# A change to a kernel

A Trainium2 kernel in Tile for eight cores. Each change is traced through the code before it is run; then its result is given, and at the end why.

## The inputs

From the reference program:

~~~python
kernel_name = 'mk_decoder_preln_d1_seqx_r4_e17f54'
~~~

The reference program's inputs, by name, type and shape, before any split over the cores:

~~~text
x: bfloat16 [4, 512, 512]
ctx_2048: bfloat16 [4, 512, 512]
L0_attn_wq: bfloat16 [512, 2048]
L0_attn_wk: bfloat16 [512, 512]
L0_attn_wv: bfloat16 [512, 512]
L0_attn_wo: bfloat16 [2048, 512]
L0_ffn_Wg: bfloat16 [512, 8]
L0_ffn_W1: bfloat16 [8, 512, 704]
L0_ffn_W3: bfloat16 [8, 512, 704]
L0_ffn_W2: bfloat16 [8, 704, 512]
L0_ffn_sw1: bfloat16 [512, 704]
L0_ffn_sw3: bfloat16 [512, 704]
L0_ffn_sw2: bfloat16 [704, 512]
~~~

## The kernel

This version passes the check below.

~~~python
import numpy as np
import ml_dtypes
import concourse.bass as bass
from concourse import mybir
from concourse.masks import make_identity
from concourse.replica_groups import get_cc_xor_peer_info
from concourse.libnrt import logical_to_physical_core_id, get_dma_mask_from_physical, CoreAddress
F32 = mybir.dt.float32
BF = mybir.dt.bfloat16
I32 = mybir.dt.int32
U32 = mybir.dt.uint32
AF = mybir.ActivationFunctionType
ALU = mybir.AluOpType
AX = mybir.AxisListType
POOL = mybir.EngineType.Pool
SPLIT = 2.0 ** 20
SUBN = 1.5 * 2.0 ** 14
GRP = [list(range(8))]
PAIR = [[0, 1], [2, 3], [4, 5], [6, 7]]
MT = [128, 128, 128, 128, 96, 96]
MO = [0, 128, 256, 384, 512, 608]
def input_shard_spec():
    b = ("core_a", "core_b")
    a = ("core_a", "core_b", "hbm")
    return {
        "x": (b, None, None),
        "ctx_2048": (b, None, None),
        "L0_attn_wq": (None, "hbm"),
        "L0_attn_wk": (None, "hbm"),
        "L0_attn_wv": (None, "hbm"),
        "L0_attn_wo": ("hbm", None),
        "L0_ffn_W1": (a, None, None),
        "L0_ffn_W3": (a, None, None),
        "L0_ffn_W2": (a, None, None),
    }
def _rope_table():
    pos = np.arange(512, dtype=np.float32)
    fr = (10000.0 ** (-np.arange(0, 64, 2, dtype=np.float32) / 64)).astype(np.float32)
    th = np.outer(fr, pos).astype(np.float32)
    cs = np.stack([np.cos(th), np.sin(th)], 1)
    return np.tile(cs, (4, 1, 1)).astype(ml_dtypes.bfloat16)
def kernel(tc, ins, outs):
    nc = tc.nc
    V, S, G, T, SP = nc.vector, nc.scalar, nc.gpsimd, nc.tensor, nc.sync
    pid = nc.partition_id(engines=[mybir.EngineType.DVE])
    par = pid % 2
    with (
        tc.sbuf_pool(name="cst", bufs=1) as cst,
        tc.sbuf_pool(name="big", bufs=1) as big,
        tc.sbuf_pool(name="wrk", bufs=2) as wrk,
        tc.sbuf_pool(name="sml", bufs=4) as sml,
        tc.psum_pool(name="psA", bufs=2) as psA,
        tc.psum_pool(name="psB", bufs=2) as psB,
        tc.psum_pool(name="psC", bufs=2) as psC,
        tc.tile_pool(name="drm", bufs=1, space=bass.MemoryType.DRAM) as drm,
    ):
        xt = big.tile([128, 4, 512], BF, name="xt")
        xsrc = ins["x"][0].rearrange("(n p) d -> p n d", p=128)
        for t in range(4):
            SP.dma_start(out=xt[:, t], in_=xsrc[:, t])
        wk = big.tile([128, 4, 256], BF, name="wk")
        SP.dma_start(out=wk[:], in_=ins["L0_attn_wk"].rearrange("(n p) d -> p n d", p=128))
        cs = cst.tile([128, 2, 512], BF, name="cs")
        SP.dma_start(out=cs[:], in_=nc.inline_tensor(_rope_table(), name="ropetab")[:])
        wq = big.tile([128, 4, 1024], BF, name="wq", tag="wqsel")
        wqs = ins["L0_attn_wq"].rearrange("(n p) d -> p n d", p=128)
        for t in range(4):
            SP.dma_start(out=wq[:, t], in_=wqs[:, t])
        wv = big.tile([128, 4, 256], BF, name="wv")
        SP.dma_start(out=wv[:], in_=ins["L0_attn_wv"].rearrange("(n p) d -> p n d", p=128))
        cx = big.tile([128, 4, 512], BF, name="cx")
        SP.dma_start(out=cx[:], in_=ins["ctx_2048"][0].rearrange("(n p) d -> p n d", p=128))
        wo = big.tile([128, 8, 512], BF, name="wo")
        SP.dma_start(out=wo[:], in_=ins["L0_attn_wo"].rearrange("(n p) d -> p n d", p=128))
        wg = cst.tile([128, 4, 16], BF, name="wg")
        SP.dma_start(out=wg[:, :, 0:8], in_=ins["L0_ffn_Wg"].rearrange("(n p) d -> p n d", p=128))
        def load_ffn(nm, a1, a3, a2):
            w1 = big.tile([128, 4, 704], BF, name=nm + "1")
            SP.dma_start(out=w1[:], in_=a1.rearrange("(n p) d -> p n d", p=128))
            w3 = big.tile([128, 4, 704], BF, name=nm + "3")
            SP.dma_start(out=w3[:], in_=a3.rearrange("(n p) d -> p n d", p=128))
            w2 = big.tile([128, 6, 512], BF, name=nm + "2")
            SP.dma_start(out=w2[:, 0:4], in_=a2[0:512].rearrange("(n p) d -> p n d", p=128))
            SP.dma_start(out=w2[0:96, 4:6], in_=a2[512:704].rearrange("(n p) d -> p n d", p=96))
            return w1, w3, w2
        sw = load_ffn("sw", ins["L0_ffn_sw1"], ins["L0_ffn_sw3"], ins["L0_ffn_sw2"])
        ew = load_ffn("ew", ins["L0_ffn_W1"][0], ins["L0_ffn_W3"][0], ins["L0_ffn_W2"][0])
        ones = cst.tile([128, 512], BF, name="ones")
        V.memset(ones[:], 1.0)
        wrm = psC.tile([128, 512], F32, name="mm")
        for _ in range(13):
            T.matmul(wrm[:], lhsT=ones[:, 0:128], rhs=ones[:], start=True, stop=True)
        V.memset(wg[:, :, 8:9], 1.0 / 512.0)
        ident = cst.tile([128, 128], BF, name="ident")
        make_identity(nc, ident[:])
        identf = cst.tile([128, 128], F32, name="identf")
        iot8 = cst.tile([128, 8], F32, name="iot8")
        G.iota(iot8[:], pattern=[[1, 8]], base=0, channel_multiplier=0, allow_small_or_imprecise_dtypes=True)
        own1 = cst.tile([128, 1], F32, name="own1")
        V.tensor_copy(own1[:], iot8[:, bass.ds(par, 1)])
        own0 = cst.tile([128, 1], F32, name="own0")
        V.tensor_scalar(own0[:], own1[:], -1.0, 1.0, ALU.mult, ALU.add)
        vx = big.tile([128, 4, 4, 65], BF, name="vx")
        def rsqrt(y, var, n, eps=1e-5):
            vh = sml.tile([128, n], F32, name="vh%d" % n)
            V.tensor_scalar(vh[:], var, eps, 0.5, ALU.add, ALU.mult)
            V.tensor_scalar(y.bitcast(I32), vh[:].bitcast(I32), -0.5, float(0x5F3759DF - (1 << 22)), ALU.mult, ALU.add)
            for _ in range(2):
                t = sml.tile([128, n], F32, name="nt%d" % n)
                if n == 1:
                    V.scalar_tensor_tensor(t[:], y, vh[:], y, ALU.mult, ALU.mult)
                else:
                    V.tensor_tensor(t[:], y, y, ALU.mult)
                    V.tensor_tensor(t[:], t[:], vh[:], ALU.mult)
                V.scalar_tensor_tensor(y, t[:], 1.5, y, ALU.subtract, ALU.mult)
            return vh
        def ln_stats(src):
            st = sml.tile([128, 6], F32, name="st")
            V.bn_stats(st[:], src)
            mv = sml.tile([128, 2], F32, name="mv")
            V.bn_aggr(mv[:], st[:])
            return mv
        def transpose4(src, dst, d2=None):
            tp = psC.tile([128, 4, 128], BF, name="mm")
            for k in range(4):
                T.transpose(tp[:, k], src[:, k * 128:(k + 1) * 128], ident[:])
            S.copy(dst[:, 0:2], tp[:, 0:2])
            V.tensor_copy(dst[:, 2:4], tp[:, 2:4])
        def e4m3_round(q, d, a, b):
            V.scalar_tensor_tensor(d[:, a:b], q[:, a:b], SPLIT, q[:, a:b], ALU.mult, ALU.subtract)
            V.scalar_tensor_tensor(q[:, a:b], q[:, a:b], SPLIT, d[:, a:b], ALU.mult, ALU.subtract)
            V.tensor_scalar(q[:, a:b], q[:, a:b], SUBN, SUBN, ALU.add, ALU.subtract)
        xnT = big.tile([128, 4, 512], BF, name="xnT")
        mv4 = cst.tile([128, 4, 2], F32, name="mv4")
        for t in range(4):
            st = sml.tile([128, 6], F32, name="st")
            V.bn_stats(st[:], xt[:, t])
            V.bn_aggr(mv4[:, t], st[:])
        rs4 = cst.tile([128, 4], F32, name="rs4")
        rsqrt(rs4[:], mv4[:, :, 1], 4)
        nb4 = cst.tile([128, 4], F32, name="nb4")
        V.scalar_tensor_tensor(nb4[:], mv4[:, :, 0], -1.0, rs4[:], ALU.mult, ALU.mult)
        for t in range(4):
            xn = wrk.tile([128, 512], BF, name="xn")
            if t % 2 == 0:
                V.tensor_scalar(xn[:], xt[:, t], mv4[:, t, 0:1], rs4[:, t:t + 1], ALU.subtract, ALU.mult)
            else:
                S.activation(xn[:], xt[:, t], AF.Identity, bias=nb4[:, t:t + 1], scale=rs4[:, t:t + 1])
            transpose4(xn[:], xnT[:, :, t * 128:(t + 1) * 128])
        def proj_rope(lhs, outA, outB):
            ps = psA.tile([128, 2, 512], F32, name="big")
            for hf in range(2):
                for k in range(4):
                    T.matmul(ps[:, hf], lhsT=lhs(k, hf), rhs=xnT[:, k], start=(k == 0), stop=(k == 3))
            ab = wrk.tile([128, 2, 512], BF, name="ab")
            S.copy(ab[:], ps[:])
            c = wrk.tile([128, 2, 512], BF, name="rc")
            s = wrk.tile([128, 2, 512], BF, name="rsn")
            V.tensor_mul(c[:], ab[:], cs[:, 0:1].to_broadcast([128, 2, 512]))
            V.tensor_mul(s[:], ab[:], cs[:, 1:2].to_broadcast([128, 2, 512]))
            V.tensor_sub(outA, c[:, 0], s[:, 1])
            V.tensor_add(outB, c[:, 1], s[:, 0])
        kAB = big.tile([128, 2, 512], BF, name="kAB")
        wkp = big.tile([128, 4, 2, 128], BF, name="wkp")
        wk5 = wk[:].rearrange("p k (g h d) -> p k g h d", g=4, h=2)
        for h in range(2):
            G.tensor_copy(wkp[:, :, h].rearrange("p k (g d) -> p k g d", g=4), wk5[:, :, :, h])
        proj_rope(lambda k, hf: wkp[:, k, hf], kAB[:, 0], kAB[:, 1])
        qAB = big.tile([128, 2, 4, 512], BF, name="qAB")
        wqp = big.tile([128, 4, 8, 128], BF, name="wqp", tag="wqx")
        for k in range(4):
            (G.tensor_copy, V.tensor_copy, G.tensor_copy, S.copy)[k](
                wqp[:, k].rearrange("p c (g d) -> p c g d", g=4), wq[:, k].rearrange("p (g c d) -> p c g d", g=4, c=8))
        for j in range(4):
            proj_rope(lambda k, hf, j=j: wqp[:, k, 2 * j + hf], qAB[:, 0, j], qAB[:, 1, j])
        G.memset(vx[:, :, :, 64:65], 1.0)
        for t in range(4):
            ps = psC.tile([128, 256], F32, name="mm")
            for k in range(4):
                T.matmul(ps[:], lhsT=xnT[:, k, t * 128:(t + 1) * 128], rhs=wv[:, k], start=(k == 0), stop=(k == 3))
            S.copy(vx[:, t, :, 0:64], ps[:].rearrange("p (g d) -> p g d", g=4))
        def attn_scores(qb):
            pts = []
            for kb in range(qb + 1):
                sp = [psA.tile([128, 2, 512], F32, name="big") for _ in range(2)]
                for gp in range(2):
                    for hf in range(2):
                        for g in (2 * gp, 2 * gp + 1):
                            r = slice(32 * g, 32 * g + 32)
                            T.matmul(sp[gp][:, g % 2], lhsT=kAB[r, hf, kb * 128:(kb + 1) * 128],
                                     rhs=qAB[r, hf, :, qb * 128:(qb + 1) * 128], start=(hf == 0), stop=(hf == 1),
                                     tile_position=(32 * g, 0))
                pt = wrk.tile([128, 4, 4, 128], BF, name="pt", bufs=6)
                for gp in range(2):
                    sl = pt[:, 2 * gp:2 * gp + 2]
                    S.activation(sl.rearrange("p a j q -> p (a j q)"), sp[gp][:].rearrange("p a q -> p (a q)"),
                                 AF.Exp, scale=0.125)
                    if kb == qb:
                        s8 = sl.rearrange("p a j q -> p (a j) q")
                        G.affine_select(out=s8, in_=s8, compare_op=ALU.is_ge, fill=0.0, base=0,
                                        pattern=[[0, 8], [1, 128]], channel_multiplier=-1)
                pts.append(pt)
            return pts
        def attn_out(qb, pts):
            o = wrk.tile([128, 16, 64], BF, name="o")
            for g in range(4):
                pv = psB.tile([128, 4, 65], F32, name="pv")
                for j in range(4):
                    for kb in range(qb + 1):
                        T.matmul(pv[:, j], lhsT=pts[kb][:, g, j], rhs=vx[:, kb, g], start=(kb == 0), stop=(kb == qb))
                rc = sml.tile([128, 4], F32, name="rcp")
                V.reciprocal(rc[:], pv[:, :, 64])
                V.tensor_tensor(o[:, 4 * g:4 * g + 4], pv[:, :, 0:64], rc[:].unsqueeze(2).to_broadcast([128, 4, 64]), ALU.mult)
            o2 = o[:].rearrange("p h d -> p (h d)")
            oT = wrk.tile([128, 8, 128], BF, name="oT")
            for hh in range(2):
                transpose4(o2[:, 512 * hh:512 * hh + 512], oT[:, 4 * hh:4 * hh + 4])
            ps = psC.tile([128, 512], F32, name="mm")
            for c in range(8):
                T.matmul(ps[:], lhsT=oT[:, c], rhs=wo[:, c], start=(c == 0), stop=(c == 7))
            return ps
        part = [big.tile([128, 2, 512], BF, name=f"part{i}") for i in range(2)]
        acc = [big.tile([128, 512], F32, name=f"acc{i}") for i in range(2)]
        def attn_fin(i, slot, ps):
            S.copy(part[i][:, slot], ps[:])
            if slot == 0:
                xo = xt[:].rearrange("p a d -> p (a d)")[:, bass.ds((par * 2 + (1 - i)) * 512, 512)]
                V.scalar_tensor_tensor(acc[i][:], ps[:], own1[:], xo, ALU.mult, ALU.add)
            else:
                V.scalar_tensor_tensor(acc[i][:], ps[:], own0[:], acc[i][:], ALU.mult, ALU.add)
        p3 = attn_scores(3)
        p1 = attn_scores(1)
        attn_fin(0, 0, attn_out(3, p3))
        p2 = attn_scores(2)
        attn_fin(0, 1, attn_out(1, p1))
        p0 = attn_scores(0)
        attn_fin(1, 0, attn_out(2, p2))
        attn_fin(1, 1, attn_out(0, p0))
        V.tensor_copy(identf[:], ident[:])
        ca = cst.tile([128, 16], F32, name="ca")
        V.tensor_reduce(ca[:], cx[:].rearrange("p n (b k) -> p (n b) k", b=4), axis=AX.X, op=ALU.max,
                        apply_absolute_value=True)
        cps = psC.tile([16, 128], F32, name="mm")
        T.transpose(cps[:], ca[:], identf[:])
        cm = cst.tile([16, 1], F32, name="cm")
        V.tensor_reduce(cm[:], cps[:], axis=AX.X, op=ALU.max)
        cmb = cst.tile([16, 128], F32, name="cmb")
        V.tensor_copy(cmb[:], cm[:].to_broadcast([16, 128]))
        cps2 = psC.tile([128, 16], F32, name="mm")
        T.matmul(cps2[:], lhsT=cmb[:], rhs=identf[0:16, 0:16], start=True, stop=True)
        cinv = cst.tile([128, 16], F32, name="cinv")
        V.tensor_scalar(cinv[:], cps2[:], 1e-6, 1.0 / 448.0, ALU.max, ALU.mult)
        csc = cst.tile([128, 16], F32, name="csc")
        V.reciprocal(csc[:], cinv[:])
        wT = big.tile([128, 4, 512], BF, name="wT")
        cdq = []
        for n in range(4):
            q = wrk.tile([128, 512], F32, name="cq", tag="x1")
            d = wrk.tile([128, 512], F32, name="cd", tag="rsn")
            q3 = q[:].rearrange("p (b k) -> p b k", b=4)
            G.tensor_tensor(q3, cx[:, n].rearrange("p (b k) -> p b k", b=4),
                            csc[:, n * 4:n * 4 + 4].unsqueeze(2).to_broadcast([128, 4, 128]), ALU.mult)
            e4m3_round(q, d, 0, 512)
            dq = wrk.tile([128, 512], BF, name="cdq", bufs=4)
            G.tensor_tensor(dq[:].rearrange("p (b k) -> p b k", b=4), q3,
                            cinv[:, n * 4:n * 4 + 4].unsqueeze(2).to_broadcast([128, 4, 128]), ALU.mult)
            transpose4(dq[:], wT[:, :, n * 128:(n + 1) * 128])
            cdq.append(dq)
        gps = psC.tile([128, 4, 16], F32, name="mm")
        for k in range(4):
            for n in range(4):
                T.matmul(gps[:, k, 0:9], lhsT=cdq[n][:, k * 128:(k + 1) * 128], rhs=wg[:, n, 0:9], start=(n == 0), stop=(n == 3))
        gw = cst.tile([128, 4, 16], BF, name="gw")
        V.tensor_copy(gw[:, :, 0:9], gps[:, :, 0:9])
        cwp = psC.tile([128, 8], F32, name="mm")
        for k in range(4):
            T.matmul(cwp[:], lhsT=ones[:, 0:128], rhs=wg[:, k, 0:8], start=(k == 0), stop=(k == 3))
        cw = cst.tile([128, 8], F32, name="cw")
        V.tensor_copy(cw[:], cwp[:])
        ustr = cst.tile([128, 128], BF, name="ustr")
        G.memset(ustr[:], 1.0)
        G.affine_select(out=ustr[:], in_=ustr[:], compare_op=ALU.is_gt, fill=0.0, base=0,
                        pattern=[[1, 128]], channel_multiplier=-1)
        em = cst.tile([128, 8], F32, name="em")
        V.tensor_reduce(em[:], identf[:].rearrange("p (t e) -> p e t", e=8), axis=AX.X, op=ALU.add)
        tpre = cst.tile([128, 16, 8], BF, name="tpre")
        V.tensor_copy(tpre[:], em[:].unsqueeze(1).to_broadcast([128, 16, 8]))
        G.affine_select(out=tpre[:], in_=tpre[:], compare_op=ALU.is_gt, fill=0.0, base=0,
                        pattern=[[8, 16], [0, 8]], channel_multiplier=-1)
        iot = cst.tile([128, 256], BF, name="iot")
        G.iota(iot[:], pattern=[[1, 256]], base=1, channel_multiplier=0, allow_small_or_imprecise_dtypes=True)
        def ffn_up(w1, w3, rhs, hT, cols):
            for m0, m1, w in ((0, 4, 128), (4, 6, 96)):
                n = m1 - m0
                pp = psA.tile([128, 2, 4, 128], F32, name="big")
                for a, ww in enumerate((w1, w3)):
                    for m in range(m0, m1):
                        for k in range(4):
                            T.matmul(pp[0:w, a, m - m0], lhsT=ww[:, k, MO[m]:MO[m] + w], rhs=rhs[:, k, cols],
                                     start=(k == 0), stop=(k == 3))
                th = wrk.tile([128, 4, 128], F32, name="th", tag="ab")
                S.activation(th[0:w, 0:n], pp[0:w, 0, 0:n], AF.Tanh, scale=0.5)
                u = wrk.tile([128, 4, 128], F32, name="sg", tag="rc")
                V.scalar_tensor_tensor(u[0:w, 0:n], th[0:w, 0:n], 1.0, pp[0:w, 0, 0:n], ALU.add, ALU.mult)
                V.scalar_tensor_tensor(hT[0:w, m0:m1, cols], u[0:w, 0:n], 0.5, pp[0:w, 1, 0:n], ALU.mult, ALU.mult)
        def ffn_down(w2, hT, c):
            ps = psC.tile([128, 512], F32, name="mm")
            for m in range(6):
                T.matmul(ps[:], lhsT=hT[0:MT[m], m, c * 128:(c + 1) * 128], rhs=w2[0:MT[m], m], start=(m == 0), stop=(m == 5))
            return ps
        x2 = big.tile([128, 2, 512], F32, name="x2")
        x3 = [big.tile([128, 512], BF, name=f"x3_{i}") for i in range(2)]
        x3T = big.tile([128, 4, 256], BF, name="x3T")
        rs3 = cst.tile([128, 2], F32, name="rs3")
        l8 = cst.tile([128, 2, 8], F32, name="l8")
        m8 = cst.tile([128, 2, 8], F32, name="m8")
        oh = cst.tile([128, 2, 8], BF, name="oh")
        xall = [big.tile([128, 8, 512], BF, name=f"xall{i}", tag=("wqx", "xall1")[i]) for i in range(2)]
        ohall = cst.tile([128, 8, 16], BF, name="ohall")
        hS = big.tile([128, 6, 256], BF, name="hS")
        def stage2(i):
            lt = 1 - i
            cols = slice(lt * 128, lt * 128 + 128)
            recv = big.tile([128, 512], BF, name=f"recv{i}")
            with tc.collective(replica_groups=GRP, shared_outs=[recv[:]], sems=1, alternate_barrier_sems=True) as cc:
                (r,) = cc.sems
                for arm in tc.SwitchCoreId([POOL], n=512):
                    p = get_cc_xor_peer_info(arm.logical, 1, node_id_4=arm.node_id_4)
                    cc.remote_dma(recv[:], part[i][:, arm.logical % 2], remote_sem=r, pid=p.peer_pid,
                                  routing_id=p.peer_routing_id, dma_engine_mask=p.peer_dma_mask)
                cc.wait_inc(r, 16, acquire=[recv[:]])
            x1 = wrk.tile([128, 512], F32, name="x1")
            V.tensor_tensor(x1[:], acc[i][:], recv[:], ALU.add)
            mv = ln_stats(x1[:])
            xc = wrk.tile([128, 512], F32, name="xc", tag="rsn")
            V.tensor_scalar(xc[:], x1[:], mv[:, 0:1], None, ALU.subtract)
            am = sml.tile([128, 4], F32, name="am")
            V.tensor_reduce(am[:], xc[:].rearrange("p (b k) -> p b k", b=4), axis=AX.X, op=ALU.max,
                            apply_absolute_value=True)
            rs = sml.tile([128, 1], F32, name="rs")
            vh = rsqrt(rs[:], mv[:, 1:2], 1)
            cl = sml.tile([128, 1], F32, name="cl")
            V.tensor_scalar(cl[:], vh[:], rs[:], 2e-4, ALU.mult, ALU.mult)
            ainv = sml.tile([128, 4], F32, name="ainv")
            V.tensor_scalar(ainv[:], am[:], cl[:], 1.0 / 448.0, ALU.max, ALU.mult)
            asc = sml.tile([128, 4], F32, name="asc")
            V.reciprocal(asc[:], ainv[:])
            dsc = sml.tile([128, 4], F32, name="dsc")
            V.tensor_scalar(dsc[:], ainv[:], rs[:], None, ALU.mult)
            d = wrk.tile([128, 512], F32, name="qd", tag="ab")
            dq = wrk.tile([128, 4, 128], BF, name="adq")
            for h in range(2):
                for b in (2 * h, 2 * h + 1):
                    xb = xc[:, b * 128:(b + 1) * 128]
                    V.tensor_scalar(xb, xb, asc[:, b:b + 1], None, ALU.mult)
                e4m3_round(xc, d, 256 * h, 256 * h + 256)
                for b in (2 * h, 2 * h + 1):
                    xb = xc[:, b * 128:(b + 1) * 128]
                    if b < 3:
                        S.activation(dq[:, b], xb, AF.Copy, scale=dsc[:, b:b + 1])
                    else:
                        V.tensor_scalar(dq[:, b], xb, dsc[:, b:b + 1], None, ALU.mult)
            x1b = wrk.tile([128, 512], BF, name="x1b")
            S.copy(x1b[:], x1[:])
            x1T = wrk.tile([128, 4, 128], BF, name="x1T")
            transpose4(x1b[:], x1T[:])
            dT = wrk.tile([128, 4, 128], BF, name="dT")
            transpose4(dq[:].rearrange("p b k -> p (b k)"), dT[:])
            lg = psB.tile([128, 16], F32, name="pv")
            for k in range(4):
                T.matmul(lg[:, 0:9], lhsT=x1T[:, k], rhs=wg[:, k, 0:9], start=(k == 0), stop=False)
            for k in range(4):
                T.matmul(lg[:, 0:9], lhsT=dT[:, k], rhs=gw[:, k, 0:9], start=False, stop=(k == 3))
            ps = psC.tile([128, 512], F32, name="mm")
            for k in range(4):
                T.matmul(ps[:], lhsT=dT[:, k], rhs=wT[:, k], start=(k == 0), stop=(k == 3))
            nm = sml.tile([128, 1], F32, name="nm")
            V.tensor_scalar(nm[:], lg[:, 8:9], -1.0, None, ALU.mult)
            V.scalar_tensor_tensor(l8[:, lt], cw[:], nm[:], lg[:, 0:8], ALU.mult, ALU.add)
            V.max(m8[:, lt], l8[:, lt])
            i8 = sml.tile([128, 8], U32, name="i8")
            V.max_index(i8[:], m8[:, lt], l8[:, lt])
            ixf = sml.tile([128, 1], F32, name="ixf")
            V.tensor_copy(ixf[:], i8[:, 0:1])
            V.tensor_scalar(oh[:, lt], iot8[:], ixf[:], None, ALU.is_equal)
            V.tensor_tensor(x2[:, lt], x1[:], ps[:], ALU.add)
            mv = ln_stats(x2[:, lt])
            rsqrt(rs3[:, lt:lt + 1], mv[:, 1:2], 1)
            V.tensor_scalar(x3[lt][:], x2[:, lt], mv[:, 0:1], rs3[:, lt:lt + 1], ALU.subtract, ALU.mult)
            if i == 1:
                with tc.collective(replica_groups=GRP, shared_outs=[ohall[:]], sems=1, alternate_barrier_sems=True) as cc:
                    (r,) = cc.sems
                    inc = cc.remote_dma_broadcast_einops(ohall[:], oh[:].rearrange("p a e -> p (a e)"), remote_sem=r,
                                                         repeat="R p f -> S p R f")
                    cc.wait_inc(r, inc, acquire=[ohall[:]])
            with tc.collective(replica_groups=GRP, shared_outs=[xall[lt][:]], sems=1, alternate_barrier_sems=True) as cc:
                (r,) = cc.sems
                inc = cc.remote_dma_broadcast_einops(xall[lt][:], x3[lt][:], remote_sem=r, repeat="R p f -> S p R f")
                cc.wait_inc(r, inc, acquire=[xall[lt][:]])
            transpose4(x3[lt][:], x3T[:, :, cols])
        def shared(lt):
            ffn_up(sw[0], sw[1], x3T, hS, slice(lt * 128, lt * 128 + 128))
            ps = ffn_down(sw[2], hS, lt)
            V.tensor_tensor(x2[:, lt], x2[:, lt], ps[:], ALU.add)
        stage2(0)
        stage2(1)
        oha = ohall[:].rearrange("p r f -> p (r f)")
        ct = psB.tile([128, 128], F32, name="pv")
        T.matmul(ct[:], lhsT=oha, rhs=ones[:, 0:128], start=True, stop=True)
        cnt = cst.tile([128, 128], BF, name="cnt")
        S.copy(cnt[:], ct[:])
        pos = psB.tile([128, 16, 8], F32, name="pv")
        T.matmul(pos[:].rearrange("p t e -> p (t e)"), lhsT=ustr[:], rhs=oha, start=True, stop=False)
        T.matmul(pos[:].rearrange("p t e -> p (t e)"), lhsT=cnt[:], rhs=tpre[:].rearrange("p t e -> p (t e)"), start=False, stop=True)
        pm = cst.tile([128, 16], F32, name="pm")
        V.scalar_tensor_tensor(pm[:].unsqueeze(1), pos[:].rearrange("p t e -> p e t")[:, bass.ds(pid, 1)], 1.0,
                               ohall[:].rearrange("p r (l e) -> p e (r l)", e=8)[:, bass.ds(pid, 1)], ALU.add, ALU.mult)
        sel = big.tile([128, 16, 256], BF, name="sel", tag="wqsel")
        order = [2 * r + lt for lt in (1, 0) for r in range(8)]
        for n, t in enumerate(order):
            (G if n % 3 == 2 else V).tensor_scalar(sel[:, t], iot[:], pm[:, t:t + 1], None, ALU.is_equal)
        po = cst.tile([128, 2, 8], F32, name="po")
        V.tensor_tensor(po[:].rearrange("p l e -> p (l e)"), pos[:].rearrange("p t e -> p (t e)")[:, bass.ds(pid * 16, 16)],
                        oh[:].rearrange("p l e -> p (l e)"), ALU.mult)
        pn = cst.tile([128, 2], F32, name="pn")
        V.tensor_reduce(pn[:], po[:], axis=AX.X, op=ALU.add)
        ohf = cst.tile([128, 2, 8], F32, name="ohf")
        V.tensor_tensor(ohf[:], oh[:], iot8[:].unsqueeze(1).to_broadcast([128, 2, 8]), ALU.mult)
        en = cst.tile([128, 2], F32, name="en")
        V.tensor_reduce(en[:], ohf[:], axis=AX.X, op=ALU.add)
        kp = cst.tile([128, 2], F32, name="kp")
        V.tensor_scalar(kp[:], pn[:], 256.0, None, ALU.is_lt)
        V.tensor_scalar(pn[:], pn[:], 255.0, None, ALU.min)
        V.scalar_tensor_tensor(pn[:], en[:], 256.0, pn[:], ALU.mult, ALU.add)
        fidx = cst.tile([128, 2], U32, name="fidx")
        V.tensor_copy(fidx[:], pn[:])
        shared(1)
        shared(0)
        xdT = big.tile([128, 4, 256], BF, name="xdT")
        dp = [psB.tile([128, 2, 256], F32, name="pv") for _ in range(2)]
        for n, (lt, r) in enumerate([(lt, r) for lt in (1, 0) for r in range(8)]):
            for k in range(4):
                T.matmul(dp[k // 2][:, k % 2], lhsT=xall[lt][:, r, k * 128:(k + 1) * 128], rhs=sel[:, 2 * r + lt],
                         start=(n == 0 and k % 2 == 0), stop=(n == 15 and k % 2 == 1))
        S.copy(xdT[:, 0:2], dp[0][:])
        V.tensor_copy(xdT[:, 2:4], dp[1][:])
        hE = big.tile([128, 6, 256], BF, name="hE")
        oeall = drm.tile([2048, 512], BF, name="oeall")
        oev = oeall[:].rearrange("(r s p) f -> s r p f", r=8, s=2)
        oe = [big.tile([128, 512], BF, name=f"oe{c}") for c in range(2)]
        with tc.collective(replica_groups=GRP, shared_outs=[oeall[:]], sems=1, alternate_barrier_sems=True) as cc:
            (r,) = cc.sems
            inc = 0
            for c in range(2):
                ffn_up(ew[0], ew[1], xdT, hE, slice(c * 128, c * 128 + 128))
                ps = ffn_down(ew[2], hE, c)
                S.copy(oe[c][:], ps[:])
                inc += cc.remote_dma_broadcast_einops(oev[c], oe[c][:], remote_sem=r, repeat="R p f -> S R p f")
            cc.wait_inc(r, inc, acquire=[oeall[:]])
        gk = cst.tile([128, 2], F32, name="gk")
        for lt in range(2):
            nm = sml.tile([128, 1], F32, name="gnm")
            V.scalar_tensor_tensor(nm[:], m8[:, lt, 0:1], -1.0, rs3[:, lt:lt + 1], ALU.mult, ALU.mult)
            e8 = sml.tile([128, 8], F32, name="e8")
            es = sml.tile([128, 1], F32, name="es")
            S.activation(e8[:], l8[:, lt], AF.Exp, bias=nm[:], scale=rs3[:, lt:lt + 1], accum_out=es[:])
            gt_ = sml.tile([128, 1], F32, name="gt_")
            V.reciprocal(gt_[:], es[:])
            V.tensor_tensor(gk[:, lt:lt + 1], gt_[:], kp[:, lt:lt + 1], ALU.mult)
        fin = big.tile([128, 2, 512], BF, name="fin")
        gt = big.tile([128, 2, 512], BF, name="gt")
        for c in range(2):
            G.indirect_dma_start(gt[:, c], None, oeall[:], bass.IndirectOffsetOnAxis(fidx[:, c:c + 1], 0))
            V.scalar_tensor_tensor(fin[:, c], gt[:, c], gk[:, c:c + 1], x2[:, c], ALU.mult, ALU.add)
        with tc.collective(replica_groups=GRP, shared_outs=[xall[0][:], xall[1][:]], sems=1, alternate_barrier_sems=True) as cc:
            (r,) = cc.sems
            inc = 0
            for c in range(2):
                inc += cc.remote_dma_broadcast_einops(xall[c][:], fin[:, c], remote_sem=r, repeat="R p f -> S p R f")
            cc.wait_inc(r, inc, acquire=[xall[0][:], xall[1][:]])
        od = outs[0][:, :, :].rearrange("b (n p) d -> p (b n) d", p=128).rearrange("p (n c) d -> c p n d", c=2)
        for c in range(2):
            for q in range(2):
                (SP, S)[q % 2].dma_start(out=od[c][:, 4 * q:4 * q + 4], in_=xall[c][:, 4 * q:4 * q + 4])
~~~

## The check

Each version is built for the chip and then run in the instruction-level simulator with its race detector on. The run must end, and the outputs must be finite and agree with the reference within bounds. A version can fail by a data race, a semaphore race, a deadlock, NaN or inf, wrong values, a read of memory that it has not written, or a refusal by the build. The simulator fills memory that was never written with NaN and refuses most reads of bytes that still belong to an earlier tile. Tile gives a tile its slot at its first write; tiles of one tag take their slots in the order in which the code first writes them, while other ready work may be reordered; a deadlock over slots is found when the kernel is built.

## Change 1, to the kernel above

~~~diff
--- before.py
+++ after.py
@@ -88,18 +88,10 @@
         ones = cst.tile([128, 512], BF, name="ones")
         V.memset(ones[:], 1.0)
         wrm = psC.tile([128, 512], F32, name="mm")
-        for _ in range(13):
+        for _ in range(17):
             T.matmul(wrm[:], lhsT=ones[:, 0:128], rhs=ones[:], start=True, stop=True)
-        V.memset(wg[:, :, 8:9], 1.0 / 512.0)
         ident = cst.tile([128, 128], BF, name="ident")
         make_identity(nc, ident[:])
-        identf = cst.tile([128, 128], F32, name="identf")
-        iot8 = cst.tile([128, 8], F32, name="iot8")
-        G.iota(iot8[:], pattern=[[1, 8]], base=0, channel_multiplier=0, allow_small_or_imprecise_dtypes=True)
-        own1 = cst.tile([128, 1], F32, name="own1")
-        V.tensor_copy(own1[:], iot8[:, bass.ds(par, 1)])
-        own0 = cst.tile([128, 1], F32, name="own0")
-        V.tensor_scalar(own0[:], own1[:], -1.0, 1.0, ALU.mult, ALU.add)
         vx = big.tile([128, 4, 4, 65], BF, name="vx")
         def rsqrt(y, var, n, eps=1e-5):
             vh = sml.tile([128, n], F32, name="vh%d" % n)
@@ -136,17 +128,18 @@
             st = sml.tile([128, 6], F32, name="st")
             V.bn_stats(st[:], xt[:, t])
             V.bn_aggr(mv4[:, t], st[:])
+        eps = cst.tile([128, 1], F32, name="eps")
+        G.memset(eps[:], 1e-5)
         rs4 = cst.tile([128, 4], F32, name="rs4")
-        rsqrt(rs4[:], mv4[:, :, 1], 4)
-        nb4 = cst.tile([128, 4], F32, name="nb4")
-        V.scalar_tensor_tensor(nb4[:], mv4[:, :, 0], -1.0, rs4[:], ALU.mult, ALU.mult)
+        S.activation(rs4[:], mv4[:, :, 1], AF.Sqrt, bias=eps[:])
+        V.reciprocal(rs4[:], rs4[:])
         for t in range(4):
-            xn = wrk.tile([128, 512], BF, name="xn")
-            if t % 2 == 0:
-                V.tensor_scalar(xn[:], xt[:, t], mv4[:, t, 0:1], rs4[:, t:t + 1], ALU.subtract, ALU.mult)
-            else:
-                S.activation(xn[:], xt[:, t], AF.Identity, bias=nb4[:, t:t + 1], scale=rs4[:, t:t + 1])
-            transpose4(xn[:], xnT[:, :, t * 128:(t + 1) * 128])
+            xn = wrk.tile([128, 512], BF, name="xn", bufs=4)
+            V.tensor_scalar(xn[:], xt[:, t], mv4[:, t, 0:1], rs4[:, t:t + 1], ALU.subtract, ALU.mult)
+            tp = (psC, psB)[t // 2].tile([128, 4, 128], BF, name=("mm", "pv")[t // 2])
+            for k in range(4):
+                T.transpose(tp[:, k], xn[:, k * 128:(k + 1) * 128], ident[:])
+            (S.copy, V.tensor_copy)[t // 2](xnT[:, :, t * 128:(t + 1) * 128], tp[:])
         def proj_rope(lhs, outA, outB):
             ps = psA.tile([128, 2, 512], F32, name="big")
             for hf in range(2):
@@ -169,37 +162,55 @@
         qAB = big.tile([128, 2, 4, 512], BF, name="qAB")
         wqp = big.tile([128, 4, 8, 128], BF, name="wqp", tag="wqx")
         for k in range(4):
-            (G.tensor_copy, V.tensor_copy, G.tensor_copy, S.copy)[k](
+            (V if k == 3 else G).tensor_copy(
                 wqp[:, k].rearrange("p c (g d) -> p c g d", g=4), wq[:, k].rearrange("p (g c d) -> p c g d", g=4, c=8))
-        for j in range(4):
-            proj_rope(lambda k, hf, j=j: wqp[:, k, 2 * j + hf], qAB[:, 0, j], qAB[:, 1, j])
+        def q_proj(half, jp):
+            tk = slice(256 * half, 256 * half + 256)
+            ps = psA.tile([128, 2, 2, 256], F32, name="big")
+            for jj in range(2):
+                for hf in range(2):
+                    for k in range(4):
+                        T.matmul(ps[:, jj, hf], lhsT=wqp[:, k, 4 * jp + 2 * jj + hf], rhs=xnT[:, k, tk], start=(k == 0), stop=(k == 3))
+            ab = wrk.tile([128, 2, 2, 256], BF, name="ab")
+            S.copy(ab[:], ps[:])
+            c = wrk.tile([128, 2, 2, 256], BF, name="rc")
+            s = wrk.tile([128, 2, 2, 256], BF, name="rsn")
+            for z, dst in ((0, c), (1, s)):
+                V.tensor_mul(dst[:].rearrange("p j h t -> p (j h) t"), ab[:].rearrange("p j h t -> p (j h) t"),
+                             cs[:, z, tk].unsqueeze(1).to_broadcast([128, 4, 256]))
+            V.tensor_sub(qAB[:, 0, 2 * jp:2 * jp + 2, tk], c[:, :, 0], s[:, :, 1])
+            V.tensor_add(qAB[:, 1, 2 * jp:2 * jp + 2, tk], c[:, :, 1], s[:, :, 0])
+        q_proj(1, 0)
+        q_proj(1, 1)
         G.memset(vx[:, :, :, 64:65], 1.0)
-        for t in range(4):
-            ps = psC.tile([128, 256], F32, name="mm")
-            for k in range(4):
-                T.matmul(ps[:], lhsT=xnT[:, k, t * 128:(t + 1) * 128], rhs=wv[:, k], start=(k == 0), stop=(k == 3))
-            S.copy(vx[:, t, :, 0:64], ps[:].rearrange("p (g d) -> p g d", g=4))
-        def attn_scores(qb):
+        def v_proj():
+            for t in range(4):
+                ps = psC.tile([128, 256], F32, name="mm")
+                for k in range(4):
+                    T.matmul(ps[:], lhsT=xnT[:, k, t * 128:(t + 1) * 128], rhs=wv[:, k], start=(k == 0), stop=(k == 3))
+                S.copy(vx[:, t, :, 0:64], ps[:].rearrange("p (g d) -> p g d", g=4))
+        def attn_scores(qb, between=()):
             pts = []
             for kb in range(qb + 1):
-                sp = [psA.tile([128, 2, 512], F32, name="big") for _ in range(2)]
-                for gp in range(2):
+                pt = wrk.tile([128, 4, 4, 128], BF, name="pt", bufs=6)
+                for jh in range(2):
+                    sp = psA.tile([128, 4, 2, 128], F32, name="big")
                     for hf in range(2):
-                        for g in (2 * gp, 2 * gp + 1):
+                        for g in range(4):
                             r = slice(32 * g, 32 * g + 32)
-                            T.matmul(sp[gp][:, g % 2], lhsT=kAB[r, hf, kb * 128:(kb + 1) * 128],
-                                     rhs=qAB[r, hf, :, qb * 128:(qb + 1) * 128], start=(hf == 0), stop=(hf == 1),
-                                     tile_position=(32 * g, 0))
-                pt = wrk.tile([128, 4, 4, 128], BF, name="pt", bufs=6)
-                for gp in range(2):
-                    sl = pt[:, 2 * gp:2 * gp + 2]
-                    S.activation(sl.rearrange("p a j q -> p (a j q)"), sp[gp][:].rearrange("p a q -> p (a q)"),
-                                 AF.Exp, scale=0.125)
+                            T.matmul(sp[:, g], lhsT=kAB[r, hf, kb * 128:(kb + 1) * 128],
+                                     rhs=qAB[r, hf, 2 * jh:2 * jh + 2, qb * 128:(qb + 1) * 128],
+                                     start=(hf == 0 and g % 2 == 0), stop=(hf == 1 and g % 2 == 1), tile_position=(32 * g, 0))
+                    sl = pt[:, :, 2 * jh:2 * jh + 2]
+                    S.activation(sl, sp[:], AF.Exp, scale=0.125)
                     if kb == qb:
-                        s8 = sl.rearrange("p a j q -> p (a j) q")
-                        G.affine_select(out=s8, in_=s8, compare_op=ALU.is_ge, fill=0.0, base=0,
-                                        pattern=[[0, 8], [1, 128]], channel_multiplier=-1)
+                        for gp in range(2):
+                            s4 = sl[:, 2 * gp:2 * gp + 2]
+                            G.affine_select(out=s4, in_=s4, compare_op=ALU.is_ge, fill=0.0, base=0,
+                                            pattern=[[0, 2], [0, 2], [1, 128]], channel_multiplier=-1)
                 pts.append(pt)
+                if kb < len(between):
+                    between[kb]()
             return pts
         def attn_out(qb, pts):
             o = wrk.tile([128, 16, 64], BF, name="o")
@@ -228,25 +239,36 @@
                 V.scalar_tensor_tensor(acc[i][:], ps[:], own1[:], xo, ALU.mult, ALU.add)
             else:
                 V.scalar_tensor_tensor(acc[i][:], ps[:], own0[:], acc[i][:], ALU.mult, ALU.add)
-        p3 = attn_scores(3)
-        p1 = attn_scores(1)
-        attn_fin(0, 0, attn_out(3, p3))
-        p2 = attn_scores(2)
-        attn_fin(0, 1, attn_out(1, p1))
-        p0 = attn_scores(0)
-        attn_fin(1, 0, attn_out(2, p2))
-        attn_fin(1, 1, attn_out(0, p0))
+        recvs = [big.tile([128, 512], BF, name=f"recv{i}") for i in range(2)]
+        def exchange(i):
+            recv = recvs[i]
+            with tc.collective(replica_groups=GRP, shared_outs=[recv[:]], sems=1, alternate_barrier_sems=True) as cc:
+                (r,) = cc.sems
+                for arm in tc.SwitchCoreId([POOL], n=512):
+                    p = get_cc_xor_peer_info(arm.logical, 1, node_id_4=arm.node_id_4)
+                    cc.remote_dma(recv[:], part[i][:, arm.logical % 2], remote_sem=r, pid=p.peer_pid,
+                                  routing_id=p.peer_routing_id, dma_engine_mask=p.peer_dma_mask)
+                cc.wait_inc(r, 16, acquire=[recv[:]])
+        p3 = attn_scores(3, [v_proj, lambda: q_proj(0, 0), lambda: q_proj(0, 1)])
+        identf = cst.tile([128, 128], F32, name="identf")
+        iot8 = cst.tile([128, 8], F32, name="iot8")
+        G.iota(iot8[:], pattern=[[1, 8]], base=0, channel_multiplier=0, allow_small_or_imprecise_dtypes=True)
+        own1 = cst.tile([128, 1], F32, name="own1")
+        V.tensor_copy(own1[:], iot8[:, bass.ds(par, 1)])
+        own0 = cst.tile([128, 1], F32, name="own0")
+        V.tensor_scalar(own0[:], own1[:], -1.0, 1.0, ALU.mult, ALU.add)
         V.tensor_copy(identf[:], ident[:])
+        V.memset(wg[:, :, 8:9], 1.0 / 512.0)
         ca = cst.tile([128, 16], F32, name="ca")
         V.tensor_reduce(ca[:], cx[:].rearrange("p n (b k) -> p (n b) k", b=4), axis=AX.X, op=ALU.max,
                         apply_absolute_value=True)
-        cps = psC.tile([16, 128], F32, name="mm")
+        cps = psB.tile([16, 128], F32, name="pv")
         T.transpose(cps[:], ca[:], identf[:])
         cm = cst.tile([16, 1], F32, name="cm")
         V.tensor_reduce(cm[:], cps[:], axis=AX.X, op=ALU.max)
         cmb = cst.tile([16, 128], F32, name="cmb")
         V.tensor_copy(cmb[:], cm[:].to_broadcast([16, 128]))
-        cps2 = psC.tile([128, 16], F32, name="mm")
+        cps2 = psB.tile([128, 16], F32, name="pv")
         T.matmul(cps2[:], lhsT=cmb[:], rhs=identf[0:16, 0:16], start=True, stop=True)
         cinv = cst.tile([128, 16], F32, name="cinv")
         V.tensor_scalar(cinv[:], cps2[:], 1e-6, 1.0 / 448.0, ALU.max, ALU.mult)
@@ -289,6 +311,15 @@
                         pattern=[[8, 16], [0, 8]], channel_multiplier=-1)
         iot = cst.tile([128, 256], BF, name="iot")
         G.iota(iot[:], pattern=[[1, 256]], base=1, channel_multiplier=0, allow_small_or_imprecise_dtypes=True)
+        p1 = attn_scores(1)
+        attn_fin(0, 0, attn_out(3, p3))
+        p2 = attn_scores(2)
+        attn_fin(0, 1, attn_out(1, p1))
+        exchange(0)
+        p0 = attn_scores(0)
+        attn_fin(1, 0, attn_out(2, p2))
+        attn_fin(1, 1, attn_out(0, p0))
+        exchange(1)
         def ffn_up(w1, w3, rhs, hT, cols):
             for m0, m1, w in ((0, 4, 128), (4, 6, 96)):
                 n = m1 - m0
@@ -321,14 +352,7 @@
         def stage2(i):
             lt = 1 - i
             cols = slice(lt * 128, lt * 128 + 128)
-            recv = big.tile([128, 512], BF, name=f"recv{i}")
-            with tc.collective(replica_groups=GRP, shared_outs=[recv[:]], sems=1, alternate_barrier_sems=True) as cc:
-                (r,) = cc.sems
-                for arm in tc.SwitchCoreId([POOL], n=512):
-                    p = get_cc_xor_peer_info(arm.logical, 1, node_id_4=arm.node_id_4)
-                    cc.remote_dma(recv[:], part[i][:, arm.logical % 2], remote_sem=r, pid=p.peer_pid,
-                                  routing_id=p.peer_routing_id, dma_engine_mask=p.peer_dma_mask)
-                cc.wait_inc(r, 16, acquire=[recv[:]])
+            recv = recvs[i]
             x1 = wrk.tile([128, 512], F32, name="x1")
             V.tensor_tensor(x1[:], acc[i][:], recv[:], ALU.add)
             mv = ln_stats(x1[:])
@@ -403,7 +427,9 @@
             ps = ffn_down(sw[2], hS, lt)
             V.tensor_tensor(x2[:, lt], x2[:, lt], ps[:], ALU.add)
         stage2(0)
+        shared(1)
         stage2(1)
+        shared(0)
         oha = ohall[:].rearrange("p r f -> p (r f)")
         ct = psB.tile([128, 128], F32, name="pv")
         T.matmul(ct[:], lhsT=oha, rhs=ones[:, 0:128], start=True, stop=True)
@@ -434,8 +460,6 @@
         V.scalar_tensor_tensor(pn[:], en[:], 256.0, pn[:], ALU.mult, ALU.add)
         fidx = cst.tile([128, 2], U32, name="fidx")
         V.tensor_copy(fidx[:], pn[:])
-        shared(1)
-        shared(0)
         xdT = big.tile([128, 4, 256], BF, name="xdT")
         dp = [psB.tile([128, 2, 256], F32, name="pv") for _ in range(2)]
         for n, (lt, r) in enumerate([(lt, r) for lt in (1, 0) for r in range(8)]):
~~~

### Trace

**Step 1. The hunks, in order.**
- Warm-up goes from 13 to 17 matmuls into `wrm` (psC, "mm"). `identf`, `iot8`, `own1`, `own0` and the `wg` column 8 memset leave this place.
- LayerNorm: `eps` is new, `rs4` comes from Sqrt and reciprocal, `nb4` is gone, `xn` gets `bufs=4`. The transposes use psC "mm" for t=0,1 and psB "pv" for t=2,3.
- The `wqp` copies: k=0..2 on GpSimd, k=3 on Vector.
- `q_proj(half, jp)` replaces the four `proj_rope` calls; `v_proj` becomes a function.
- `attn_scores`: one `[128, 4, 2, 128]` psA tile per `jh`, new start/stop flags, new mask calls, `between` hooks.
- `recvs` and `exchange` are hoisted; the constants and the ctx quantisation now follow p3; `cps` and `cps2` move to psB.
- p1, p2 and p0 follow the ctx block, with `exchange(0)` and `exchange(1)` among them; `stage2` takes `recvs[i]`.
- `shared(1)` moves between the stages, `shared(0)` after `stage2(1)`.

**Step 2. Warm-up and moved constants.** `wrm` is one bank, each matmul starts and stops alone, and nothing reads it. `own1` is read in `attn_fin(0, 0, ...)`, which now follows `V.tensor_copy(own1[:], iot8[:, bass.ds(par, 1)])`. `identf` is first read in `T.transpose(cps[:], ca[:], identf[:])`, after `V.tensor_copy(identf[:], ident[:])`. `wg[:, :, 8:9]` is first read by the `gps` matmuls, after its memset. Every reader has its writer above it.

**Step 3. LayerNorm.** Is `eps` written before Sqrt reads it? `G.memset(eps[:], 1e-5)` precedes it, all 128 partitions. `mv4[:, :, 1]` and `rs4` are both [128,4]. The reciprocal is in place, element for element. Var plus 1e-5 is positive, so Sqrt is finite; the Trainium skill's ScalarE page says its error is small beside bf16. `nb4` has no remaining reader.

Each `tp` is 4×128×2 = 1 KiB, one bank. The runs are 128 elements, even and contiguous, so the pairwise 2-byte transpose write lands in place. psB serves t=2 and t=3 with two slots, each released by its `V.tensor_copy`. Closed. `xn` grows by two 1 KiB slots; the total is not formed, the growth being small.

**Step 4. `q_proj`.** `ps` is 2×2×256×4 = 4096 B, two banks; `ps[:, jj]` is bank jj, with hf=0 in its lower and hf=1 in its upper half. Does the hf=1 start destroy hf=0? Group hf=0 runs k=0..3 to its end first; the hf=1 start clears bits, not data, and hf=0 adds nothing more. These matmuls use all 128 rows, so one row tile.

Index check: jp=1, jj=1, hf=1 gives 4+2+1 = 7, equal to 2j+hf for j=3. The rope slices are [128,2,256] on both sides. `q_proj(1, 0)` and `q_proj(1, 1)` fill tokens 256..511, so p3 (384..511) has its data; half 0 is filled inside p3, before p1 and p0. `v_proj` runs after kb=0 of p3, before any `attn_out`. All reads are covered.

**Step 5. `attn_scores`, layout and flags.** `sp` is 4×2×128×4 = 4096 B, two banks. `sp[:, g]` is 256 fp32 = 1 KiB: g=0 is bytes 0..1023 and g=1 bytes 1024..2047 of the first bank; g=2 and g=3 share the second.

By hand, jh=0:
- hf=0, g=0: start, clears the first bank's bits, writes columns 0..255.
- hf=0, g=1: no start, bits clear, overwrites columns 256..511.
- hf=0, g=2 and g=3: the same in the second bank.
- hf=1, g=0..3: bits set, all four add.

Arithmetically the flags are right if the writes land in issue order. The last trip, jh=1, repeats it on the other psA slot.

**Step 6. `attn_scores`, row tiles.** The same matmuls carry `tile_position=(32 * g, 0)`, with operands on partitions 32g..32g+31. So g=0 is row tile 0 and g=1 is row tile 32. Do two row tiles write one bank at once? In the old lines `sp[gp][:, g % 2]` was 512 fp32, a whole bank for each g, and the four g had four banks. Now g=0 and g=1 are issued back to back into one bank, all 128 output partitions, hence every quadrant; g=2 and g=3 likewise.

What could order them? Both are on TensorE, so only queue order. The Trainium skill's TensorE page says matmuls on distinct row groups run concurrently, starts about 4 ns apart, while 256 columns take over 100 ns. Its PSUM page says different row tiles cannot access one PSUM bank at the same time, that software must keep them apart, and that two such writes into one bank × quadrant raise the collision error at four or more columns. Here there are 256.

Tile serialises same-bank accesses of two engines, but gives two TensorE instructions queue order only. No line sits between `g=0` and `g=1` to separate them. The start clear by g=0 and the write by g=1 are in the same overlap. It follows to a bank conflict, in the first trip (qb=3, kb=0, jh=0, hf=0) on every core.

**Step 7. Masks and slots.** `s4` is [128,2,2,128] with pattern `[[0, 2], [0, 2], [1, 128]]`: shapes agree, and q−p ≥ 0 keeps the causal half. "pt" with six slots holds p3's 4 and p1's 2; p2's first write waits for `attn_out(3, p3)`, which is coded earlier. No cycle.

**Step 8. ctx block and exchanges.** `cps` and `cps2` take the two psB slots, each with a reader soon after; `attn_out`'s "pv" tiles come later. `exchange(0)` follows both `attn_fin(0, ...)`, so both `part[0]` slots are written; `exchange(1)` follows both `attn_fin(1, ...)`. Each has `cc.wait_inc(r, 16, acquire=[recv[:]])` before the `x1` add. The internals of the alternating barrier are not printed.

**Step 9. `shared` moves.** `shared(1)` reads `x3T` columns 128..255, written at the end of `stage2(0)` (lt=1), and updates `x2[:, 1]` after `x3[1]` was taken. `shared(0)` has the same relation to `stage2(1)`. Nothing breaks.

**Step 10. Weighing.** One fault stands: paired row tiles sharing a PSUM bank in `attn_scores`, met on any schedule because the two writes have only queue order between them. The numbers could come out right if the simulator runs matmuls strictly in turn without testing row tiles, which is the remaining doubt. The forecast is a PSUM bank conflict reported as a race.

Verdict before the run: it fails with a data race (chance of passing: 22 in 100).

### Result

The version failed with a data race.

~~~text
concourse.bass_interp.WorkerRaceCondition: Worker process crashed during simulation: 1 (exit code 1), 2 (exit code 1), 3 (exit code 1), 4 (exit code 1), 5 (exit code 1), 6 (exit code 1), 7 (exit code 1), 8 (exit code 1)
Worker 1 raised bass_rust.PsumBankConflict: PSUM bank conflict (core 0): PE WRITE(big_318) and the earlier PE WRITE(big_318) both use PSUM bank 2, partitions 0-31, and nothing orders them: the earlier instruction is PE instruction #181 and engine PE is only synchronized with PE instructions through #162. PSUM collision: two Tensor Engine matmuls from different row tiles (stationary operands at SBUF partitions 0 and 32, tiling mode 32x128) write the same PSUM bank quadrant (partitions 0-127 and 0-127) without ordering. The PE array runs different row tiles of one tiling mode concurrently; on tr [cut]
Prior Instruction I-319 :  PE Matmult wait:S[DVE_88]>=32 out=[dt.float32@big_318_set:[[1024, 128], [1, 256]]] in=[dt.bfloat16@qAB_254_set+384:[[4096, 32], [512, 2], [1, 128]], dt.bfloat16@kAB_233_set:[[1024, 32], [1, 128]]] start_tensor_calc=True stop_tensor_calc=False tile_size=(32, 128) tile_position=(0, 0) ldweights=False  layer=timed_kernel
Current Instruction I-320 :  PE Matmult out=[dt.float32@big_318_set+256:[[1024, 128], [1, 256]]] in=[dt.bfloat16@qAB_254_set+131456:[[4096, 32], [512, 2], [1, 128]], dt.bfloat16@kAB_233_set+32768:[[1024, 32], [1, 128]]] start_tensor_calc=False stop_tensor_calc=False tile_size=(32, 128) tile_position=(32, 0) ldweights=False  layer=timed_kernel
Prior Instruction Traceback:
File "kernel.py", line 252, in kernel
p3 = attn_scores(3, [v_proj, lambda: q_proj(0, 0), lambda: q_proj(0, 1)])
File "kernel.py", line 201, in attn_scores
T.matmul(sp[:, g], lhsT=kAB[r, hf, kb * 128:(kb + 1) * 128],
~~~

## Trying a fix

Step 6 found it: PE #181 (I-319, g=0, row tile 0, `big_318_set`) and I-320 (g=1, row tile 32, offset +256) share PSUM bank 2, with PE synchronized only through #162. A repair must give each g a bank; a tile per pair of groups with all four j does.

~~~diff
--- before.py
+++ after.py
@@ -194,19 +194,18 @@
             for kb in range(qb + 1):
                 pt = wrk.tile([128, 4, 4, 128], BF, name="pt", bufs=6)
-                for jh in range(2):
-                    sp = psA.tile([128, 4, 2, 128], F32, name="big")
+                for gp in range(2):
+                    sp = psA.tile([128, 2, 4, 128], F32, name="big")
                     for hf in range(2):
-                        for g in range(4):
+                        for g in (2 * gp, 2 * gp + 1):
                             r = slice(32 * g, 32 * g + 32)
-                            T.matmul(sp[:, g], lhsT=kAB[r, hf, kb * 128:(kb + 1) * 128],
-                                     rhs=qAB[r, hf, 2 * jh:2 * jh + 2, qb * 128:(qb + 1) * 128],
-                                     start=(hf == 0 and g % 2 == 0), stop=(hf == 1 and g % 2 == 1), tile_position=(32 * g, 0))
-                    sl = pt[:, :, 2 * jh:2 * jh + 2]
+                            T.matmul(sp[:, g % 2], lhsT=kAB[r, hf, kb * 128:(kb + 1) * 128],
+                                     rhs=qAB[r, hf, :, qb * 128:(qb + 1) * 128],
+                                     start=(hf == 0), stop=(hf == 1), tile_position=(32 * g, 0))
+                    sl = pt[:, 2 * gp:2 * gp + 2]
                     S.activation(sl, sp[:], AF.Exp, scale=0.125)
                     if kb == qb:
-                        for gp in range(2):
-                            s4 = sl[:, 2 * gp:2 * gp + 2]
-                            G.affine_select(out=s4, in_=s4, compare_op=ALU.is_ge, fill=0.0, base=0,
-                                            pattern=[[0, 2], [0, 2], [1, 128]], channel_multiplier=-1)
+                        s8 = sl.rearrange("p a j q -> p (a j) q")
+                        G.affine_select(out=s8, in_=s8, compare_op=ALU.is_ge, fill=0.0, base=0,
+                                        pattern=[[0, 8], [1, 128]], channel_multiplier=-1)
                 pts.append(pt)
                 if kb < len(between):
~~~

Each g now fills 4×128 fp32, one whole 2 KiB bank, so the two row tiles of a psA tile never meet; the other pair uses the other slot, and a slot's next user waits for Exp. Space is unchanged: psA keeps four banks. The masks cover the same elements. The remaining risk is a fault the early stop hid, chiefly in the hoisted exchanges or the reordered `shared` calls. A pass is likelier than not. Chance of passing: 80 in 100.

The patched version passed the check.

The run confirms that the patched version passes the whole check, hoisted exchanges and moved `shared` calls included; the patched version was not run on a chip. The patch cures the fault: each `g` of a psA tile has its own bank, with no ordering added. A bank for each `g` is one repair, not the only one, as "must" above has it: a wait between the writes of different row tiles that share a bank would also meet the rule. It gives up the `jh` split of the scores and its 256-column matmuls, but keeps one psA tile at a time and the `between` hooks. The mask hunk was not tested alone.

## Why change 1 failed

The rule: different row tiles of one tiling mode may not write the same PSUM bank and quadrant unordered. The Trainium skill's PSUM page gives it, and Tile gives two TensorE instructions queue order only, which is not enough across row tiles. Before the change `sp[gp][:, g % 2]` gave every `g` 512 fp32, a whole bank.

A chip would be harmed: the PSUM page measures two row tiles in one bank × quadrant raising `PSUM_COLLISION` at four or more columns, and here there are 256.

The trace in hindsight. The forecast before the first run was right, and step 6 decided it. Step 5's flags depend on the order that step 6 denies, as it said. Step 3 overstates one source: the ScalarE page makes no comparison with bf16, but gives Sqrt a measured 58 ULP over [1,2) against a loose budget of 65536 ULP; the patched version keeps that Sqrt. The result settles the doubt of step 10 about whether the simulator tests row tiles: it does. Step 8 rested on unprinted barrier internals; the first run stopped before showing them, but the patched version keeps those exchanges and passes.

To carry over. When a PSUM tile for matmuls at different `tile_position` rows is reshaped, work out again which bank and which 32-partition quadrants each row tile writes: different row tiles of one tiling mode that share both need a wait or an explicit drain between their writes, or outputs that do not share both, such as a 2 KiB bank each, since TensorE queue order does not separate them.
